# A change to a kernel

A Trainium2 kernel in raw Bass. Each change is traced through the code before it is run; then its result is given, and at the end why.

## The inputs

From the reference program:

~~~python
kernel_name = 'mk_gps_d1_gnn_r32_d4ed6f'
~~~

The reference program's inputs, by name, type and shape:

~~~text
x: float32 [3125, 256]
src: int32 [50000]
dst: int32 [50000]
L0_gnn_Wq: float32 [256, 256]
L0_gnn_bq: float32 [256]
L0_gnn_Wk: float32 [256, 256]
L0_gnn_bk: float32 [256]
L0_gnn_Wv: float32 [256, 256]
L0_gnn_bv: float32 [256]
L0_gnn_Wskip: float32 [256, 256]
L0_gnn_bskip: float32 [256]
L0_gnn_gamma: float32 [256]
L0_gnn_beta: float32 [256]
L0_mix_Wq: float32 [4, 256, 256]
L0_mix_Wk: float32 [4, 256, 256]
L0_mix_Wv: float32 [4, 256, 256]
L0_mix_Wo: float32 [4, 256, 256]
L0_mix_bo: float32 [4, 256]
L0_mix_ln1_g: float32 [4, 256]
L0_mix_ln1_b: float32 [4, 256]
L0_mix_W1: float32 [4, 256, 1024]
L0_mix_b1: float32 [4, 1024]
L0_mix_W2: float32 [4, 1024, 256]
L0_mix_b2: float32 [4, 256]
L0_mix_ln2_g: float32 [4, 256]
L0_mix_ln2_b: float32 [4, 256]
L0_ffn_attention_mask: float32 [8, 1, 1, 128]
L0_ffn_wr: float32 [256, 1]
L0_ffn_br: float32 [1]
L0_ffn_w1: float32 [256, 1024]
L0_ffn_b1: float32 [1024]
L0_ffn_w2: float32 [1024, 256]
L0_ffn_b2: float32 [256]
~~~

## The kernel

This version passes the check below. Parts that the changes do not touch are left out, as marked.

~~~python
import concourse.bass as bass
from concourse import mybir
from contextlib import ExitStack
F32 = mybir.dt.float32
I32 = mybir.dt.int32
ALU = mybir.AluOpType
ACT = mybir.ActivationFunctionType
AX = mybir.AxisListType
N, E, HID, HEADS, LAYERS, FF = 3125, 50000, 256, 8, 4, 1024
DH = HID // HEADS
P = 125
NT = N // P
G = 5
NG = NT // G
C = HID // 128
KC = FF // 128
EPP = E // P
T = 5
NB = EPP // T
VW = DH + 1
AW = HEADS * VW
TW = AW + HEADS
W7 = T + 2
KVW = HID + AW
NO_RUN = E
BIG = 1e30
EPS = 1e-5
GNN_SCALE = float(DH) ** -0.5
MIX_SCALE = float(DH) ** -0.25
CONSTS = 4 + 4
KEPT = max(1, int(0.5 * N)) - 1
RSQRT_SEED = float(0x5F3759DF)
class Order:
    def __init__(self, engine, sem):
        self.engine, self.sem, self.base, self.n = engine, sem, 0, 0
    def mark(self, instruction):
        self.n += 1
        instruction.then_inc(self.sem, 1)
        return self.n
    def need(self, n):
        self.engine.wait_ge(self.sem, self.base + n)
    def link(self, instruction):
        self.need(self.mark(instruction))
def gps_kernel(nc, A, out):
    ctx = ExitStack()
    with ctx:
        def sb(name, shape, dt=F32):
            return ctx.enter_context(nc.sbuf_tensor(name, shape, dt))
        def sem(name):
            return ctx.enter_context(nc.semaphore(name))
        def dram(name, shape):
            return nc.dram_tensor(name, shape, F32, kind="Internal").ap()
        kv_tab = dram("kv_tab", [N, KVW])
        q_tab = dram("q_tab", [N, HID])
        log = dram("log", [E + 2, TW])
        dst_tab = dram("dst_tab", [P, EPP])
        skip_d = dram("skip_d", [N, HID])
        xn_d = dram("xn_d", [N, HID])
        w_d = dram("w_d", [NT, P])
        xm = sb("xm", [P, NT, HID])
        qe = sb("qe", [P, NT, HID])
        kst = sb("kst", [P, NT, HID])
        vst = sb("vst", [P, NT, AW])
        vmix = vst[:, :, :].rearrange("p n (c f) -> p n c f", c=C)
        vgnn = vst[:, :, :].rearrange("p n (h f) -> p n h f", h=HEADS)
        KV = sb("KV", [P, 2, T, KVW])
        QWB = sb("QWB", [P, N])
        ring = QWB[:, 0:G * HID].rearrange("p (j f) -> p j f", j=G)
        Q = QWB[:, 0:2 * T * HID].rearrange("p (k t f) -> p k t f", k=2, t=T)
        S = sb("S", [P, 2, T, TW])
# ... lines 71 to 90 left out
        xh = sb("xh", [P, G, HID])
# ... lines 92 to 115 left out
        ident = sb("ident", [128, 128])
# ... lines 117 to 123 left out
        rstd = sb("rstd", [P, NT])
        nmr = sb("nmr", [P, NT])
# ... lines 126 to 129 left out
        kmx_b = sb("kmx_b", [P, HID])
        iota_row, lower = kmx[:, 0:P], kmx[:, P:2 * P]
# ... lines 132 to 136 left out
        BD = sb("BD", [128, C, 128])
        BDT = sb("BDT", [128, C, 128])
        dg = BDT
        hd = sb("hd", [P, TW])
        carried = hd[:, 0:AW]
        keys = sb("keys", [P, 4, HEADS])
        K2, V2 = w_o[0:HEADS, 0, 0:2 * P], w_o[0:HEADS, 1, 0:2 * P]
        F2, M2 = m_sb[0:HEADS, 0, 0:2 * P], m_sb[0:HEADS, 1, 0:2 * P]
        pen2 = BDT[0:HEADS, :, :].rearrange("h c n -> h (c n)")[:, 0:2 * P + 1]
        fac = sb("fac", [P, 2, HEADS])
        key_tile = sb("key_tile", [P, 2, NT])
        wcol = s40[:, 0:NT]
        wrow = kmx_b[0:NT, 0:P]
        cnt = BDT[0:P, :, :].rearrange("p c n -> p (c n)")[:, 0:3 * NT].rearrange("p (s n) -> p s n", s=3)
        kv_flat = KV[:, :, :, :].rearrange("p a t f -> p (a t f)")
        first_row = QWB[:, G * HID:G * HID + P]
        compared = kv_flat[:, 0:N].rearrange("p (n q) -> p n q", n=NT)
        dst_rows = kv_flat[:, 0:G * EPP].rearrange("p (j t) -> p j t", j=G)
        dst_junk = kv_flat[:, G * EPP:(G + 1) * EPP]
        fl = kv_flat[:, 0:G * TW].rearrange("p (j f) -> p j f", j=G)
        agg = QWB[:, 0:G * AW]
        mean = QWB[:, G * AW:G * AW + G * HID]
        dots = mean.rearrange("p (j f) -> p j f", j=G)
        junk = KV[:, :, :, :].rearrange("p a t f -> p (a t f)")[:, 0:N]
        bank = [ctx.enter_context(nc.psum_tensor(f"bank{i}", [128, 512], F32)) for i in range(8)]
        def psT(j):
            return bank[j % 2][:, 0:C * P].rearrange("p (c n) -> p c n", c=C)
        def psQ(j):
            return bank[2 + j % 2][0:P, 0:HID]
        def psKV(j):
            return bank[4 + j % 2][0:P, :]
        def psQK(j):
            return bank[2 + j % 2][0:P, :]
        def psVS(j):
            return bank[4 + j % 2][0:P, :]
        def psY(j):
            return bank[6 + j % 2][0:P, 0:HID]
        def psH(j, half):
            return bank[2 + 2 * (j % 2) + half][:, 0:4 * P].rearrange("p (k n) -> p k n", k=4)
        def psC(c):
            return bank[2 + c][:, 0:129]
        def psB(j):
            return bank[2 + j % 2][0:P, 0:AW]
        psX, psM = bank[7], bank[4]
# ... lines 181 to 185 left out
        xh_ready, pt_done, hT_ready = sem("xh_ready"), sem("transposed_plus_5"), sem("hT_ready_plus_2")
# ... lines 187 to 191 left out
        e_prep, e_gath, e_logits_used, e_used, e_logit, e_exp, e_state, e_scat, e_idx = (
            sem("edge_tables_ready"), [sem(f"gathered{k}") for k in range(2)],
            sem("queries_used_plus_2"), sem("keys_and_values_used_plus_2"),
            sem("logits_ready"), sem("weights_ready"), sem("sums_ready"), [sem(f"scattered{k}_plus_16") for k in range(2)],
            sem("indices_copied"))
# ... lines 197 to 205 left out
        h_done, hg_ok, y_done, y_free = sem("hidden_done"), sem("gelu_done_plus_1"), sem("ffn_done"), sem("ffn_read_plus_2")
        hd_in, hd_used = sem("first_runs_loaded"), sem("boundary_ready")
        b_t, b_k, b_m, b_f, b_d, b_e = sem("keys_transposed"), sem("keys_ready"), sem("maxima_found"), sem("maxima_transposed"), sem("factor_logits_ready"), sem("factors_ready")
        x_in, xn_in, skip_in = sem("x_reloaded"), sem("normalised_x_reloaded"), sem("skips_reloaded")
        f_run = [sem(f"runs_gathered{j}") for j in range(G)]
        f_used, oh_ok, oh_ps = sem("runs_summed_plus_5"), sem("onehots_ready"), sem("boundary_sums_plus_1")
        f_pre, f_gelu, f_xmx, x1_ok = sem("gnn_out_ready_plus_1"), sem("gnn_gelu_done"), sem("residuals_added"), sem("x1_normalised")
        y_norm, y_normed, x1_norm = sem("gnn_layer_norm_ready"), sem("gnn_rows_normalised"), sem("x1_layer_norm_ready")
        xx_ok = sem("x1_used")
        w_ok, w_t, w_row, w_st, w_b = sem("w_ready"), sem("w_transposed"), sem("w_row_ready"), sem("w_stored"), sem("w_spread")
        f_y, o_ok, o_st = sem("ffn_rows_ready"), sem("out_ready"), sem("out_stored")
        dve_order, act_order, pool_order = sem("dve_order"), sem("act_order"), sem("pool_order")
        x_v = A["x"].rearrange("(n p) f -> p n f", p=P)
        out_v = out.rearrange("(n p) f -> p n f", p=P)
        kv_v = kv_tab.rearrange("(n p) f -> p n f", p=P)
        q_v = q_tab.rearrange("(n p) f -> p n f", p=P)
        skip_v = skip_d.rearrange("(n p) f -> p n f", p=P)
        xn_v = xn_d.rearrange("(n p) f -> p n f", p=P)
        log_v = log[0:E, :].rearrange("(p t) f -> p t f", p=P)
        def row(v):
            return v.rearrange("(a n) -> a n", a=1)
        PER_LAYER = 3 * NT
        def w_a(L, i):
            return L * PER_LAYER + i + NT
        def w_c1(L, i):
            return L * PER_LAYER + i + 2 * NT
        def w_c2(L, i):
            return L * PER_LAYER + i + 3 * NT
        def w_f(i):
            return i + NT + LAYERS * PER_LAYER
        def settle(engine):
            engine.sem_inc(waited, 1)
        def groups(engine, body):
            with engine.Fori(0, NG - 1) as g:
                body(g, False)
            body(NG - 1, True)
        block = ctx.enter_context(nc.Block())
        @block.sync
        def _(sp):
            sp.dma_start(dst_i[:, :], A["dst"].rearrange("(p t) -> p t", p=P)).then_inc(s_dst, 16)
            for g in range(NG):
                sp.dma_start(xm[:, g * G:(g + 1) * G, :], x_v[:, g * G:(g + 1) * G, :]).then_inc(s_x[g], 16)
            for i, w in enumerate(("L0_gnn_Wq", "L0_gnn_Wk", "L0_gnn_Wv", "L0_gnn_Wskip")):
                sp.dma_start(w_big[:, :, i * HID:(i + 1) * HID], A[w].rearrange("(c k) n -> k c n", k=128)).then_inc(s_wg, 16)
            for i, b in enumerate(("L0_gnn_bq", "L0_gnn_bk", "L0_gnn_bv", "L0_gnn_bskip")):
                sp.dma_start(gnn_b[:, i * HID:(i + 1) * HID], row(A[b]).to_broadcast([P, HID])).then_inc(s_wg, 16)
            sp.dma_start(src_i[:, :], A["src"].rearrange("(p t) -> p t", p=P)).then_inc(s_idx, 16)
            sp.wait_ge(d_f, 1)
            sp.dma_start(dst_tab, dst_f[:, :]).then_inc(d_st, 16)
            for t, (g_, b_) in ((ln1, ("L0_mix_ln1_g", "L0_mix_ln1_b")), (ln2, ("L0_mix_ln2_g", "L0_mix_ln2_b"))):
                for i, v in enumerate((g_, b_)):
                    sp.dma_start(t[:, i, :, :], A[v].rearrange("l (c k) -> k l c", k=128), allow_slow_non_contiguous=True).then_inc(s_const, 16)
            sp.dma_start(b1_mix[:, :, :], A["L0_mix_b1"].rearrange("l (c k) -> k l c", k=128), allow_slow_non_contiguous=True).then_inc(s_const, 16)
            sp.dma_start(b1_ffn[:, :], A["L0_ffn_b1"].rearrange("(c k) -> k c", k=128), allow_slow_non_contiguous=True).then_inc(s_const, 16)
            sp.dma_start(b2_row[:, :], row(A["L0_ffn_b2"])).then_inc(s_const, 16)
            sp.dma_start(br_b[:, :], row(A["L0_ffn_br"]).to_broadcast([P, 1])).then_inc(s_const, 16)
            with sp.Fori(0, NG) as g:
                sp.wait_ge(gp_free, g * G + G + 2)
                settle(sp)
                sp.wait_ge(xh_copied, g * G + G + G)
                settle(sp)
                sp.dma_start(q_v[:, bass.ds(g * G, G), :], qe[:, bass.ds(g * G, G), :]).then_inc(gp_stored, 16)
                sp.dma_start(kv_v[:, bass.ds(g * G, G), 0:HID], kst[:, bass.ds(g * G, G), :]).then_inc(gp_stored, 16)
                sp.dma_start(kv_v[:, bass.ds(g * G, G), HID:KVW], vst[:, bass.ds(g * G, G), :]).then_inc(gp_stored, 16)
                sp.dma_start(xn_v[:, bass.ds(g * G, G), :], xm[:, bass.ds(g * G, G), :]).then_inc(gp_stored, 16)
                sp.dma_start(skip_v[:, bass.ds(g * G, G), :], ring[:, :, :]).then_inc(gp_stored, 16)
            with sp.Fori(0, LAYERS) as L:
                sp.wait_ge(ctx_done, L + 1)
                for i, w in enumerate(("L0_mix_Wq", "L0_mix_Wk", "L0_mix_Wv")):
                    sp.dma_start(w_qkv[:, :, i * HID:(i + 1) * HID], A[w][bass.ds(L, 1), :, :].rearrange("l (c k) n -> k (l c) n", k=128)).then_inc(s_wqkv, 16)
                sp.wait_ge(m_ok, L + 1)
                sp.dma_start(w_o[:, :, :], A["L0_mix_Wo"][bass.ds(L, 1), :, :].rearrange("l (c k) n -> k (l c) n", k=128)).then_inc(s_wo, 16)
                sp.dma_start(bo_b[:, :], A["L0_mix_bo"][bass.ds(L, 1), :].to_broadcast([DH, HID])).then_inc(s_wo, 16)
                sp.wait_ge(gp_done, NT)
                sp.wait_ge(y_free, L * NT + 2)
                sp.dma_start(w_big[:, :, :], A["L0_mix_W1"][bass.ds(L, 1), :, :].rearrange("l (c k) n -> k (l c) n", k=128)).then_inc(s_w1, 16)
                sp.dma_start(w_down[:, :, :], A["L0_mix_W2"][bass.ds(L, 1), :, :].rearrange("l (c k) n -> k (l c) n", k=128)).then_inc(s_w2, 16)
                sp.dma_start(b2_b[:, :], A["L0_mix_b2"][bass.ds(L, 1), :].to_broadcast([P, HID])).then_inc(s_w2, 16)
            sp.wait_ge(ctx_done, LAYERS + 1)
            for i, v in enumerate(("L0_gnn_gamma", "L0_gnn_beta")):
                sp.dma_start(vecs[:, i, :], row(A[v]).to_broadcast([P, HID])).then_inc(s_vec, 16)
            sp.dma_start(vecs[:, 2, :], A["L0_ffn_wr"].rearrange("n a -> a n").to_broadcast([P, HID])).then_inc(s_vec, 16)
            sp.dma_start(kst[:, :, :], xn_v).then_inc(xn_in, 16)
            sp.dma_start(vst[:, :, 0:HID], skip_v).then_inc(skip_in, 16)
            sp.wait_ge(at_free, LAYERS * NT + 2)
            sp.dma_start(qe[:, :, :], x_v).then_inc(x_in, 16)
            sp.wait_ge(y_free, LAYERS * NT + 2)
            sp.dma_start(w_big[:, :, :], A["L0_ffn_w1"].rearrange("(c k) n -> k c n", k=128)).then_inc(s_w1, 16)
            sp.dma_start(w_down[:, :, :], A["L0_ffn_w2"].rearrange("(c k) n -> k c n", k=128)).then_inc(s_w2, 16)
            sp.wait_ge(w_row, 1)
            sp.dma_start(w_d, wrow[:, :]).then_inc(w_st, 16)
            sp.wait_ge(w_st, 16)
            sp.dma_start(QWB[:, :], w_d.rearrange("n p -> (n p)").rearrange("(a f) -> a f", a=1).to_broadcast([P, N])).then_inc(w_b, 16)
            with sp.Fori(0, NG) as g:
                sp.wait_ge(o_ok, g + 1)
                sp.dma_start(out_v[:, bass.ds(g * G, G), :], vst[:, bass.ds(g * G, G), 0:HID]).then_inc(o_st, 16)
            sp.wait_ge(o_st, 16 * NG)
        @block.gpsimd
        def _(gp):
            order = Order(gp, pool_order)
            gp.memset(ident[:, :], 0.0).then_inc(gn, 1)
            gp.memset(ones[:, :], 1.0).then_inc(gn, 1)
            gp.memset(zeros[:, :], 0.0)
            gp.memset(hd[:, 0:AW], 0.0).then_inc(gn, 1)
            gp.memset(hd[:, AW:TW], -BIG).then_inc(gn, 1)
            gp.wait_ge(gn, 4)
            gp.iota(iota_tile[:, :], pattern=[[P, NT]], base=0, channel_multiplier=0, allow_small_or_imprecise_dtypes=True).then_inc(gn, 1)
            gp.iota(part_base[:, :], pattern=[[0, 1]], base=0, channel_multiplier=EPP, allow_small_or_imprecise_dtypes=True).then_inc(gn, 1)
            gp.iota(node[:, :], pattern=[[P, NT]], base=0, channel_multiplier=1, allow_small_or_imprecise_dtypes=True).then_inc(gn, 1)
            gp.affine_select(out=ident[:, :], in_=ident[:, :], compare_op=ALU.not_equal, fill=1.0, base=0,
                             pattern=[[-1, 128]], channel_multiplier=1).then_inc(gn, 1)
            def gather(b, k, between=None):
# ... lines 318 to 321 left out
                for t in range(T):
                    gp.indirect_dma_start(out=Q[:, k, t, :], out_offset=None, in_=q_tab,
                                          in_offset=bass.IndirectOffsetOnAxis(ap=idx[:, k, 1, t:t + 1], axis=0)).then_inc(e_gath[k], 16)
                if between:
                    between()
                gp.wait_ge(e_used, b + 1)
                settle(gp)
                for t in range(T):
                    gp.indirect_dma_start(out=KV[:, k, t, :], out_offset=None, in_=kv_tab,
                                          in_offset=bass.IndirectOffsetOnAxis(ap=idx[:, k, 0, t:t + 1], axis=0)).then_inc(e_gath[k], 16)
            def store(b, k):
                gp.wait_ge(e_state, b + 1)
                settle(gp)
                gp.dma_start(log_v[:, bass.ds(b * T, T), :], S[:, k, :, :]).then_inc(e_scat[k], 16)
# ... lines 336 to 355 left out
            PER = 2 * 2
            start = order.n
            def turn(r, more=True, between=None):
                order.base, order.n = start + r * PER, 0
                for k in range(2):
                    if more:
                        gather(2 * r + 2 + k, k, between if k == 0 else None)
                    store(2 * r + k, k)
            def bias(L, g):
                gp.wait_ge(xh_ready, w_c2(L, g * G + G - 1) + 1)
                settle(gp)
                for j in range(G):
                    ins = gp.tensor_tensor(xm[:, g * G + j, :], xm[:, g * G + j, :], b2_b[:, :], ALU.add)
                ins.then_inc(b2_ok, 1)
            def layer(L, more):
# ... lines 371 to 376 left out
                with gp.Fori(0, NG) as g:
                    for j in range(G):
                        i = g * G + j
                        gp.wait_ge(pt_done, w_c1(L, i) + 1)
                        settle(gp)
                        gp.tensor_tensor(xh[:, j, :].rearrange("p (h d) -> p h d", d=DH), qe[:, i, :].rearrange("p (h d) -> p h d", d=DH),
                                         qsum[:, bass.ds(i * HEADS, HEADS)].unsqueeze(2).to_broadcast([P, HEADS, DH]), ALU.mult).then_inc(xh_ready, 1)
                gp.wait_ge(s_w2, L * 32 + 32)
                settle(gp)
# ... lines 386 to 395 left out
                gp.wait_ge(e_scat[k], 16 + 16 * (NB // 2))
            gp.wait_ge(e_state, NB)
            gp.indirect_dma_start(out=hd[:, :], out_offset=None, in_=log,
                                  in_offset=bass.IndirectOffsetOnAxis(ap=end_i[:, NT:NT + 1], axis=0)).then_inc(hd_in, 16)
            gp.wait_ge(s_vec, 3 * 16)
            gp.wait_ge(y_free, LAYERS * NT + 2)
            gp.iota(iota_row[:, :], pattern=[[1, P]], base=0, channel_multiplier=0, allow_small_or_imprecise_dtypes=True).then_inc(gn, 1)
            gp.affine_select(out=lower[:, :], in_=ones[0:P, 0:P], compare_op=ALU.is_gt, fill=0.0, base=0,
                             pattern=[[-1, P]], channel_multiplier=1).then_inc(gn, 1)
            gp.wait_ge(x_in, 16)
            base = order.n
            with gp.Fori(0, NG) as g:
                order.base, order.n = base + g * 2, 0
                for j in range(G):
                    gp.wait_ge(f_used, g * G + j + 1)
                settle(gp)
                order.link(gp.tensor_copy(part_ring[:, :], end_i[:, bass.ds(g * G, G)]))
                settle(gp)
                for j in range(G):
                    gp.indirect_dma_start(out=fl[:, j, :], out_offset=None, in_=log,
                                          in_offset=bass.IndirectOffsetOnAxis(ap=part_ring[:, j:j + 1], axis=0)).then_inc(f_run[j], 16)
                rows = qe[:, bass.ds(g * G, G), :]
                order.link(gp.tensor_tensor(rows, rows, xm[:, bass.ds(g * G, G), :], ALU.add))
                settle(gp)
                gp.tensor_tensor(rows, rows, vecs[:, 1:2, :].to_broadcast([P, G, HID]), ALU.add).then_inc(f_xmx, 1)
                assert order.n == 2
        @block.vector
        def _(v):
            order = Order(v, dve_order)
            link, mark, need = order.link, order.mark, order.need
            total = [0]
            def enter(register, per):
                order.base, order.n = total[0] + register * per, 0
            def leave(turns, per):
                assert order.n == per, (order.n, per)
                total[0] += turns * per
                order.base, order.n = 0, total[0]
            def straight():
                total[0] = order.n
            def inv_std(n0, n):
                a, y, t = nr_v[:, 0:n], nr_i[:, 0:n].bitcast(F32), nr_t[:, 0:n]
                link(nc.vector.tensor_scalar(a, mv[:, bass.ds(n0, n), 1], EPS, None, ALU.add))
                link(nc.vector.tensor_scalar(nr_i[:, 0:n], nr_v[:, 0:n].bitcast(I32), -0.5, RSQRT_SEED, ALU.mult, ALU.add))
                for step in range(3):
                    link(nc.vector.tensor_tensor(t, y, y, ALU.mult))
                    link(nc.vector.tensor_tensor(t, t, a, ALU.mult))
                    link(nc.vector.tensor_scalar(t, t, -0.5, 1.5, ALU.mult, ALU.add))
                    link(nc.vector.tensor_tensor(rstd[:, bass.ds(n0, n)] if step == 2 else y, y, t, ALU.mult))
                link(nc.vector.scalar_tensor_tensor(out=nmr[:, bass.ds(n0, n)], in0=mv[:, bass.ds(n0, n), 0], scalar=-1.0,
                                                    in1=rstd[:, bass.ds(n0, n)], op0=ALU.mult, op1=ALU.mult))
            INV = 15
# ... lines 447 to 493 left out
            def aggregate(g):
                settle(v)
                for j in range(G):
                    n = mark(nc.vector.bn_aggr(mvs[:, j, :], bst[:, j, :]))
                need(n)
                settle(v)
                link(nc.vector.tensor_copy(mv[:, bass.ds(g * G, G), :], mvs[:, :, :]))
            def stats(g):
                for j in range(G):
                    n = mark(nc.vector.bn_stats(bst[:, j, :], xm[:, g * G + j, :]))
                need(n)
                aggregate(g)
# ... lines 506 to 512 left out
            def rows_of_x(i, j):
                v.wait_ge(pt_done, i + 1)
                v.wait_ge(xh_copied, i + 1)
                nc.vector.tensor_scalar(xh[:, j, :], xm[:, i, :], mv[:, i, 0:1], rstd[:, bass.ds(i, 1)],
                                        ALU.subtract, ALU.mult).then_inc(xh_ready, 1)
            for j in range(G):
                rows_of_x(j, j)
# ... lines 520 to 549 left out
            v.sem_inc(d_ok, 1)
            v.wait_ge(xh_ready, NT)
            mark(nc.vector.memset(mv[:, :, 0], 0.0))
            link(nc.vector.tensor_tensor(mv[:, :, 1], mv[:, :, 1], rstd[:, :], ALU.mult))
            link(nc.vector.tensor_tensor(mv[:, :, 1], mv[:, :, 1], rstd[:, :], ALU.mult))
            straight()
            def seven(t):
                return t.rearrange("p (h w) -> p h w", h=HEADS)
            def edge_logits(b, turn, k):
                prev = 1 - k
                v.wait_ge(e_gath[k], turn * (2 * T * 16) + 2 * T * 16)
                link(nc.vector.tensor_copy(sm[:, k, :], same[:, bass.ds(b * T, T)]))
                mark(nc.vector.tensor_scalar(seven(P7[:, 0:HEADS * W7])[:, :, 1:1 + T],
                                                   sm[:, k, :].unsqueeze(1).to_broadcast([P, HEADS, T]),
                                                   -1.0, BIG, ALU.add, ALU.mult))
                mark(nc.vector.tensor_copy(seven(L7[:, k, :])[:, :, 0], seven(M7[:, prev, :])[:, :, T]))
                link(nc.vector.tensor_tensor(Q[:, k, :, :], Q[:, k, :, :], KV[:, k, :, 0:HID], ALU.mult))
                link(nc.vector.tensor_reduce(out=seven(L7[:, k, :])[:, :, 1:1 + T].rearrange("p h t -> p t h"),
                                             in_=Q[:, k, :, :].rearrange("p t (h d) -> p t h d", d=DH), axis=AX.X, op=ALU.add))
                v.sem_inc(e_logits_used, 1)
                link(nc.vector.tensor_tensor_scan(F7[:, :], P7[:, 0:HEADS * W7], L7[:, k, :], initial=-BIG, op0=ALU.add, op1=ALU.max))
                link(nc.vector.tensor_tensor_scan(M7[:, k, ::-1], P7[:, 1:HEADS * W7 + 1][:, ::-1], F7[:, ::-1], initial=-BIG,
                                                  op0=ALU.add, op1=ALU.max))
                nc.vector.tensor_tensor(E7[:, k, :], L7[:, k, :], M7[:, k, :], ALU.subtract).then_inc(e_logit, 1)
            def edge_sums(b, turn, k):
                prev = 1 - k
                v.wait_ge(e_scat[k], turn * 16 + 16)
                v.wait_ge(e_exp, b + 1)
                w = seven(E7[:, k, :])
# ... lines 579 to 591 left out
            EDGE = 10 + T
            def edge_steps(turn):
                b = 2 * turn
                edge_logits(b, turn, 0)
                yield
                edge_sums(b, turn, 0)
                edge_logits(b + 1, turn, 1)
                yield
                edge_sums(b + 1, turn, 1)
                yield
            v.wait_ge(gp_stored, 5 * 16 * NG + 1)
            nc.vector.memset(vmix[:, :, :, 128:129], 1.0).then_inc(mix_start, 1)
            def residual(L, g, done, free, prepare=None):
                for j in range(G + 1):
                    i = g * G + j
                    if j < G:
                        v.wait_ge(done, L * NT + i + 1)
                        nc.vector.tensor_tensor(xm[:, i, :], psY(j), xm[:, i, :], ALU.add).then_inc(free, 1)
                        if prepare:
                            prepare(j)
# ... lines 612 to 631 left out
            LA = 2 * G + 2 * EDGE
            assert NB == LAYERS * 2 * NG * 2
            with v.Fori(0, LAYERS) as L:
                LAYER = (INV + 1) + NG * LA + 4 + (NG + 1) + 12 + NG * (1 + 2 * G) + INV + NG * (1 + 2 * G + 2 * EDGE)
                lbase = total[0] + L * LAYER
                used = [0]
                def part(register, per):
                    order.base, order.n = lbase + used[0] + register * per, 0
                def end_part(turns, per):
                    assert order.n == per, (order.n, per)
                    used[0] += turns * per
# ... lines 643 to 698 left out
                PER = 1 + 2 * G
# ... lines 700 to 707 left out
                PER = 1 + 2 * G + 2 * EDGE
# ... lines 709 to 713 left out
                    def logits(j):
                        if j in (1, 3):
                            edge_logits(2 * turn + j // 2, turn, j // 2)
# ... lines 717 to 764 left out
            with v.Fori(0, NG) as g:
# ... lines 766 to 784 left out
                link(nc.vector.tensor_tensor(mean.rearrange("p (x d) -> p x d", d=DH), heads(agg)[:, :, 0:DH],
                                             s40[:, :].unsqueeze(2).to_broadcast([P, G * HEADS, DH]), ALU.mult))
                nc.vector.tensor_tensor(rows_of(vst, g), rows_of(vst, g), mean.rearrange("p (j f) -> p j f", j=G), ALU.add).then_inc(f_pre, 1)
            leave(NG, per_group)
            v.wait_ge(xn_in, 16)
            def group_stats(g):
                settle(v)
                for j in range(G):
                    n = mark(nc.vector.bn_stats(bst[:, j, :], vst[:, g * G + j, 0:HID]))
                need(n)
                aggregate(g)
            per_group = 2 + 2 * G
            with v.Fori(0, NG) as g:
                enter(g, per_group)
                v.wait_ge(f_gelu, g + 1)
                settle(v)
                link(nc.vector.tensor_tensor(rows_of(vst, g), rows_of(vst, g), rows_of(kst, g), ALU.add))
                group_stats(g)
            leave(NG, per_group)
            inv_std(0, NT)
            v.sem_inc(y_norm, 1)
            straight()
            per_group = 3 + 2 * G
            with v.Fori(0, NG) as g:
                enter(g, per_group)
                v.wait_ge(y_normed, g * G + G)
                settle(v)
                link(nc.vector.tensor_tensor(rows_of(vst, g), rows_of(vst, g), vecs[:, 0:1, :].to_broadcast([P, G, HID]), ALU.mult))
                v.wait_ge(f_xmx, g + 1)
                settle(v)
                link(nc.vector.tensor_tensor(rows_of(vst, g), rows_of(vst, g), rows_of(qe, g), ALU.add))
                group_stats(g)
            leave(NG, per_group)
            inv_std(0, NT)
            v.sem_inc(x1_norm, 1)
            straight()
            per_group = G + 1
            with v.Fori(0, NG) as g:
                enter(g, per_group)
                v.wait_ge(x1_ok, g * G + G)
                settle(v)
                for j in range(G):
                    i = g * G + j
                    mark(nc.vector.scalar_tensor_tensor(out=dots[:, j, :], in0=kst[:, i, :], scalar=1.0, in1=vecs[:, 2, :],
                                                        op0=ALU.mult, op1=ALU.mult, accum_out=wcol[:, bass.ds(i, 1)]))
                link(nc.vector.tensor_tensor(rows_of(qe, g), rows_of(vst, g), rows_of(kst, g), ALU.add))
            leave(NG, per_group)
            v.sem_inc(xx_ok, 1)
            link(nc.vector.tensor_scalar(wcol[:, :], wcol[:, :], br_b[:, 0:1], None, ALU.add))
            v.sem_inc(w_ok, 1)
            v.wait_ge(w_t, 1)
            link(nc.vector.tensor_copy(wrow[:, :], psX[0:NT, 0:P]))
            v.sem_inc(w_row, 1)
            v.wait_ge(w_b, 16)
            link(nc.vector.memset(cnt[:, :, :], 0.0))
            for n in range(NT):
                w = wcol[:, n:n + 1]
                if n:
                    link(nc.vector.tensor_scalar(junk[:, 0:n * P], QWB[:, 0:n * P], w, 0.0, ALU.is_ge, ALU.add, accum_out=cnt[:, 0, n:n + 1]))
                link(nc.vector.tensor_scalar(junk[:, n * P:N], QWB[:, n * P:N], w, 0.0, ALU.is_gt, ALU.add, accum_out=cnt[:, 1, n:n + 1]))
                link(nc.vector.scalar_tensor_tensor(out=junk[:, n * P:(n + 1) * P], in0=QWB[:, n * P:(n + 1) * P], scalar=w, in1=lower[:, :],
                                                    op0=ALU.is_equal, op1=ALU.mult, accum_out=cnt[:, 2, n:n + 1]))
            link(nc.vector.tensor_tensor(cnt[:, 0, :], cnt[:, 0, :], cnt[:, 1, :], ALU.add))
            link(nc.vector.tensor_tensor(cnt[:, 0, :], cnt[:, 0, :], cnt[:, 2, :], ALU.add))
            link(nc.vector.scalar_tensor_tensor(out=wcol[:, :], in0=cnt[:, 0, :], scalar=float(KEPT) - 0.5, in1=wcol[:, :],
                                                op0=ALU.is_lt, op1=ALU.mult))
            with v.Fori(0, NG) as g:
                for j in range(G):
                    i = g * G + j
                    v.wait_ge(f_y, i + 3)
                    ins = nc.vector.scalar_tensor_tensor(out=vst[:, i, 0:HID], in0=vst[:, i, 0:HID], scalar=wcol[:, bass.ds(i, 1)],
                                                         in1=qe[:, i, :], op0=ALU.mult, op1=ALU.add)
                ins.then_inc(o_ok, 1)
        @block.scalar
        def _(act):
            order = Order(act, act_order)
            def turned(w, j, gain, shift):
                act.wait_ge(pt_done, w + 1 + G)
                if gain is None:
                    nc.scalar.activation(hT[:, j % 3, :, :], psT(j), ACT.Copy).then_inc(hT_ready, 1)
                else:
                    nc.scalar.activation(hT[:, j % 3, 0, :], psT(j)[:, 0, :], ACT.Identity, scale=gain[0], bias=shift[0])
                    nc.scalar.activation(hT[:, j % 3, 1, :], psT(j)[:, 1, :], ACT.Identity, scale=gain[1], bias=shift[1]).then_inc(hT_ready, 1)
            def normalised(w, i, j):
                act.wait_ge(pt_done, w + 1)
                settle(act)
                nc.scalar.activation(xh[:, j, :], xm[:, i, :], ACT.Identity, scale=rstd[:, bass.ds(i, 1)],
                                     bias=nmr[:, bass.ds(i, 1)]).then_inc(xh_ready, 1)
            def hidden(h0, i, j, function, bias):
                for half in range(2):
                    act.wait_ge(h_done, h0 + i * 2 + half + 1)
                    for k in range(4):
                        ins = nc.scalar.activation(hg[:, j % 2, 4 * half + k, :], psH(j, half)[:, k, :], function,
                                                   bias=bias[:, 4 * half + k:4 * half + k + 1])
                    ins.then_inc(hg_ok, 1)
            with act.Fori(0, NG) as g:
                for j in range(G):
                    i = g * G + j
                    act.wait_ge(xh_ready, i + 1)
                    nc.scalar.activation(xm[:, i, :], xh[:, j, :], ACT.Copy).then_inc(xh_copied, 1)
                    turned(i, j, None, None)
            def edge_weights(turn, k):
                act.wait_ge(e_logit, 2 * turn + k + 1)
                nc.scalar.activation(E7[:, k, :], E7[:, k, :], ACT.Exp, scale=GNN_SCALE).then_inc(e_exp, 1)
            act.wait_ge(s_const, 16 * CONSTS)
            act.wait_ge(mix_start, 1)
            with act.Fori(0, LAYERS) as L:
# ... lines 892 to 904 left out
                def projections(g, last):
                    for j in range(G):
# ... lines 907 to 910 left out
                        nc.scalar.activation(kst[:, i, :], psKV(j)[:, 0:HID], ACT.Copy)
                        nc.scalar.activation(vmix[:, i, :, 0:128], psKV(j)[:, HID:2 * HID].rearrange("p (c f) -> p c f", c=C), ACT.Copy).then_inc(qk_act, 1)
                        if not last:
                            normalised(w_a(L, i + G), i + G, j)
                        act.wait_ge(qsub, L * NT + i + 3)
                        nc.scalar.activation(qe[:, i, :], qe[:, i, :], ACT.Exp, scale=MIX_SCALE).then_inc(qexp, 1)
                        if j in (0, 2):
                            edge_weights(L * (2 * NG) + g, j // 2)
                groups(act, projections)
                with act.Fori(0, NG) as g:
                    for j in range(G):
                        act.wait_ge(kd, L * NT + g * G + j + 1)
                        nc.scalar.activation(ek[:, j, :], ek[:, j, :], ACT.Exp, scale=MIX_SCALE).then_inc(ek_ok, 1)
                with act.Fori(0, NG) as g:
                    for j in range(G):
# ... lines 926 to 931 left out
                def ffn(g, last):
                    for j in range(G):
                        i = g * G + j
                        if j + 1 < G or not last:
                            turned(w_c2(L, i + 1), (j + 1) % G, gain2, shift2)
                        hidden(L * (2 * NT), i, j, ACT.Gelu, cur_b1)
                        if not last:
                            normalised(w_c2(L, i + G), i + G, j)
                    for k in range(2):
                        edge_weights(L * (2 * NG) + NG + g, k)
                groups(act, ffn)
            act.wait_ge(b_d, 1)
            nc.scalar.activation(fac[:, :, :], fac[:, :, :], ACT.Exp, scale=GNN_SCALE).then_inc(b_e, 1)
            with act.Fori(0, NG) as g:
                act.wait_ge(f_pre, g + 2)
                settle(act)
                nc.scalar.activation(vst[:, bass.ds(g * G, G), 0:HID], vst[:, bass.ds(g * G, G), 0:HID], ACT.Gelu).then_inc(f_gelu, 1)
            for ready, out_rows, done in ((y_norm, vst, y_normed), (x1_norm, kst, x1_ok)):
                act.wait_ge(ready, 1)
                with act.Fori(0, NT) as i:
                    nc.scalar.activation(out_rows[:, i, 0:HID], vst[:, i, 0:HID], ACT.Identity, scale=rstd[:, bass.ds(i, 1)],
                                         bias=nmr[:, bass.ds(i, 1)]).then_inc(done, 1)
            act.wait_ge(x1_ok, NT)
            def copied(i, j):
                act.wait_ge(pt_done, w_f(i) + 1)
                nc.scalar.activation(xh[:, j, :], kst[:, i, :], ACT.Copy).then_inc(xh_ready, 1)
            for j in range(G):
                copied(j, j)
            turned(w_f(0), 0, None, None)
            def routed_ffn(g, last):
                for j in range(G):
                    i = g * G + j
                    if j + 1 < G or not last:
                        turned(w_f(i + 1), (j + 1) % G, None, None)
                    hidden(LAYERS * 2 * NT, i, j, ACT.Gelu_apprx_tanh, b1_ffn)
                    if not last:
                        copied(i + G, j)
                    if j:
                        ffn_rows(i - 1, j - 1)
                ffn_rows(g * G + G - 1, G - 1)
            def ffn_rows(i, j):
                act.wait_ge(xx_ok, 1)
                act.wait_ge(y_done, i + 1 + LAYERS * NT)
                nc.scalar.activation(vst[:, i, 0:HID], psY(j), ACT.Copy).then_inc(f_y, 1)
            groups(act, routed_ffn)
        @block.tensor
        def _(pe):
            mm = nc.tensor.matmul
            def room(sem, n, j):
                pe.wait_ge(sem, n + 1 + (j == 0))
            def turn(w, j):
                pe.wait_ge(xh_ready, w + 1)
                room(hT_ready, w, j)
                for c in range(C):
                    ins = nc.tensor.transpose(psT(j)[:, c, :], xh[:, j, c * 128:(c + 1) * 128], ident[0:P, 0:P])
                ins.then_inc(pt_done, 1)
            def ffn_up(i, j):
                for half in range(2):
                    for k in range(4):
                        for c in range(C):
                            ins = mm(psH(j, half)[:, k, :], w_big[:, c, (4 * half + k) * 128:(4 * half + k + 1) * 128], hT[:, j % 3, c, :],
                                     start=(c == 0), stop=(c == C - 1))
                    ins.then_inc(h_done, 1)
            def ffn_down(free, y0, h0, i, j, bias):
                room(free, y0 + i, j)
                if bias:
                    mm(psY(j), ones[0:1, 0:P], b2_row[0:1, :], start=True, stop=False)
                for half in range(2):
                    pe.wait_ge(hg_ok, h0 + i * 2 + half + 2)
                    for k in range(4 * half, 4 * half + 4):
                        ins = mm(psY(j), hg[:, j % 2, k, :], w_down[:, k, :], start=(k == 0 and not bias), stop=(k == KC - 1))
                ins.then_inc(y_done, 1)
            def ffn(w, free, y0, h0, bias):
                turn(w(0), 0)
                def up(i, j):
                    pe.wait_ge(hT_ready, w(i) + 3)
                    ffn_up(i, j)
                def group(g, last):
                    turn(w(g * G + 1), 1)
                    up(g * G, 0)
                    for j in range(G):
                        i = g * G + j
                        if j + 2 < G or (j + 2 == G and not last):
                            turn(w(i + 2), (j + 2) % G)
                        if j + 1 < G:
                            up(i + 1, j + 1)
                        ffn_down(free, y0, h0, i, j, bias)
                groups(pe, group)
            pe.wait_ge(gn, 8)
            pe.wait_ge(d_f, 1)
            mm(psX[0:P, 0:P], ends[:, 0:1].to_broadcast([P, P]), ident[0:P, 0:P], start=True, stop=True).then_inc(d_b, 1)
            pe.wait_ge(s_wg, 8 * 16)
            turn(0, 0)
            def gnn_group(g, last):
                for j in range(G):
                    i = g * G + j
                    if j + 1 < G or not last:
                        turn(i + 1, (j + 1) % G)
                    pe.wait_ge(hT_ready, i + 3)
                    room(gp_free, i, j)
                    for half, ps in enumerate((psQK(j), psVS(j))):
                        for c in range(C):
                            ins = mm(ps, hT[:, j % 3, c, :], w_big[:, c, half * 512:(half + 1) * 512], start=(c == 0), stop=(c == C - 1))
                    ins.then_inc(gp_done, 1)
            groups(pe, gnn_group)
            with pe.Fori(0, LAYERS) as L:
# ... lines 1038 to 1058 left out
                pe.wait_ge(km_dg, L + 1)
                mm(psX[0:P, 256:512], ones[:, 0:P], dg[:, :, :].rearrange("p c n -> p (c n)"), start=True, stop=True).then_inc(km_b, 1)
                for c in range(C):
                    mm(psC(c), zeros[:, 0:128], zeros[:, :], start=True, stop=False)
# ... lines 1063 to 1084 left out
                def attention(g, last):
                    for j in range(G):
                        i = g * G + j
                        if j + 1 < G or not last:
                            turn(w_c1(L, i + 1), (j + 1) % G)
                        pe.wait_ge(hT_ready, w_c1(L, i) + 3)
                        room(at_free, L * NT + i, j)
                        for c in range(C):
                            ins = mm(psY(j), hT[:, j % 3, c, :], m_sb[:, c, :], start=(c == 0), stop=(c == C - 1))
                        ins.then_inc(at_done, 1)
# ... lines 1095 to 1106 left out
            ins.then_inc(b_f, 1)
            pe.wait_ge(hd_used, 1)
            with pe.Fori(0, NG) as g:
                for j in range(G):
                    i = g * G + j
                    pe.wait_ge(oh_ok, i + 1)
                    pe.wait_ge(f_used, i + 4 + (j == 0))
                    mm(psB(j), onehots[:, j, 0, :], hd[:, 0:AW], start=True, stop=False)
                    mm(psB(j), onehots[:, j, 1, :], S[:, 1, T - 1, 0:AW], start=False, stop=True).then_inc(oh_ps, 1)
            pe.wait_ge(w_ok, 1)
            nc.tensor.transpose(psX[0:NT, 0:P], wcol[:, :], ident[0:P, 0:P]).then_inc(w_t, 1)
            pe.wait_ge(w_row, 1)
            pe.wait_ge(s_const, 16 * CONSTS)
            pe.wait_ge(s_w1, LAYERS * 16 + 16)
            pe.wait_ge(s_w2, LAYERS * 32 + 16)
            ffn(w_f, f_y, 0, LAYERS * 2 * NT, True)
INS = ["x", "src", "dst", "L0_gnn_Wq", "L0_gnn_bq", "L0_gnn_Wk", "L0_gnn_bk", "L0_gnn_Wv", "L0_gnn_bv", "L0_gnn_Wskip", "L0_gnn_bskip",
       "L0_gnn_gamma", "L0_gnn_beta", "L0_mix_Wq", "L0_mix_Wk", "L0_mix_Wv", "L0_mix_Wo", "L0_mix_bo", "L0_mix_ln1_g", "L0_mix_ln1_b",
       "L0_mix_W1", "L0_mix_b1", "L0_mix_W2", "L0_mix_b2", "L0_mix_ln2_g", "L0_mix_ln2_b", "L0_ffn_wr", "L0_ffn_br", "L0_ffn_w1",
       "L0_ffn_b1", "L0_ffn_w2", "L0_ffn_b2"]
def kernel(**inputs):
# ... lines 1128 to 1132 left out
    for name in INS:
        a = np.ascontiguousarray(inputs[name])
        arrays["in_" + name] = a
        aps[name] = nc.dram_tensor("in_" + name, a.shape, mybir.dt.from_np(a.dtype), kind="ExternalInput").ap()
    out = nc.dram_tensor("out", [N, HID], F32, kind="ExternalOutput").ap()
# ... lines 1138 to 1141 left out
~~~

## The check

Each version is built for the chip and then run in the instruction-level simulator with its race detector on. The run must end, and the outputs must be finite and agree with the reference within bounds. A version can fail by a data race, a semaphore race, a deadlock, NaN or inf, wrong values, a read of memory that it has not written, or a refusal by the build. The simulator fills memory that was never written with NaN and refuses most reads of bytes that still belong to an earlier tile. The race detector takes semaphore waits and drains, with what follows from them, as order. Queue order serves between TensorE's matmuls and transposes, except in the row-tile case below; on another engine it does not order a compute instruction's write after an earlier compute instruction's read, whatever the distance. It also counts as data races, when nothing orders them, two engines on one PSUM bank and 32-partition quadrant, reads included; two matmuls from different row tiles of one tiling mode into one bank and quadrant; and two Pool instructions in which different Q7 cores both read or both write the same 16 partitions, the cores being counted from each operand's start partition. A wait on an engine's compute instruction covers its earlier compute instructions. Most reads of SBUF or PSUM bytes last written under another tensor's name are refused, padding included.

## Change 1, to the kernel above

~~~diff
--- before.py
+++ after.py
@@ -56,7 +56,7 @@
         dst_tab = dram("dst_tab", [P, EPP])
         skip_d = dram("skip_d", [N, HID])
         xn_d = dram("xn_d", [N, HID])
-        w_d = dram("w_d", [NT, P])
+        w_d = dram("w_d", [P, NT])
         xm = sb("xm", [P, NT, HID])
         qe = sb("qe", [P, NT, HID])
         kst = sb("kst", [P, NT, HID])
@@ -146,7 +146,6 @@
         fac = sb("fac", [P, 2, HEADS])
         key_tile = sb("key_tile", [P, 2, NT])
         wcol = s40[:, 0:NT]
-        wrow = kmx_b[0:NT, 0:P]
         cnt = BDT[0:P, :, :].rearrange("p c n -> p (c n)")[:, 0:3 * NT].rearrange("p (s n) -> p s n", s=3)
         kv_flat = KV[:, :, :, :].rearrange("p a t f -> p (a t f)")
         first_row = QWB[:, G * HID:G * HID + P]
@@ -212,7 +211,7 @@
         f_pre, f_gelu, f_xmx, x1_ok = sem("gnn_out_ready_plus_1"), sem("gnn_gelu_done"), sem("residuals_added"), sem("x1_normalised")
         y_norm, y_normed, x1_norm = sem("gnn_layer_norm_ready"), sem("gnn_rows_normalised"), sem("x1_layer_norm_ready")
         xx_ok = sem("x1_used")
-        w_ok, w_t, w_row, w_st, w_b = sem("w_ready"), sem("w_transposed"), sem("w_row_ready"), sem("w_stored"), sem("w_spread")
+        w_ok, w_st, w_b = sem("w_ready"), sem("w_stored"), sem("w_spread")
         f_y, o_ok, o_st = sem("ffn_rows_ready"), sem("out_ready"), sem("out_stored")
         dve_order, act_order, pool_order = sem("dve_order"), sem("act_order"), sem("pool_order")
         x_v = A["x"].rearrange("(n p) f -> p n f", p=P)
@@ -292,10 +291,10 @@
             sp.wait_ge(y_free, LAYERS * NT + 2)
             sp.dma_start(w_big[:, :, :], A["L0_ffn_w1"].rearrange("(c k) n -> k c n", k=128)).then_inc(s_w1, 16)
             sp.dma_start(w_down[:, :, :], A["L0_ffn_w2"].rearrange("(c k) n -> k c n", k=128)).then_inc(s_w2, 16)
-            sp.wait_ge(w_row, 1)
-            sp.dma_start(w_d, wrow[:, :]).then_inc(w_st, 16)
+            sp.wait_ge(w_ok, 1)
+            sp.dma_start(w_d, wcol[:, :]).then_inc(w_st, 16)
             sp.wait_ge(w_st, 16)
-            sp.dma_start(QWB[:, :], w_d.rearrange("n p -> (n p)").rearrange("(a f) -> a f", a=1).to_broadcast([P, N])).then_inc(w_b, 16)
+            sp.dma_start(QWB[:, :], w_d.rearrange("p n -> (p n)").rearrange("(a f) -> a f", a=1).to_broadcast([P, N])).then_inc(w_b, 16)
             with sp.Fori(0, NG) as g:
                 sp.wait_ge(o_ok, g + 1)
                 sp.dma_start(out_v[:, bass.ds(g * G, G), :], vst[:, bass.ds(g * G, G), 0:HID]).then_inc(o_st, 16)
@@ -402,10 +401,9 @@
             gp.iota(iota_row[:, :], pattern=[[1, P]], base=0, channel_multiplier=0, allow_small_or_imprecise_dtypes=True).then_inc(gn, 1)
             gp.affine_select(out=lower[:, :], in_=ones[0:P, 0:P], compare_op=ALU.is_gt, fill=0.0, base=0,
                              pattern=[[-1, P]], channel_multiplier=1).then_inc(gn, 1)
-            gp.wait_ge(x_in, 16)
             base = order.n
             with gp.Fori(0, NG) as g:
-                order.base, order.n = base + g * 2, 0
+                order.base, order.n = base + g, 0
                 for j in range(G):
                     gp.wait_ge(f_used, g * G + j + 1)
                 settle(gp)
@@ -414,11 +412,14 @@
                 for j in range(G):
                     gp.indirect_dma_start(out=fl[:, j, :], out_offset=None, in_=log,
                                           in_offset=bass.IndirectOffsetOnAxis(ap=part_ring[:, j:j + 1], axis=0)).then_inc(f_run[j], 16)
+            gp.wait_ge(x_in, 16)
+            gp.wait_ge(y_free, LAYERS * NT + 2)
+            with gp.Fori(0, NG) as g:
+                order.base, order.n = base + NG + g, 0
                 rows = qe[:, bass.ds(g * G, G), :]
                 order.link(gp.tensor_tensor(rows, rows, xm[:, bass.ds(g * G, G), :], ALU.add))
                 settle(gp)
                 gp.tensor_tensor(rows, rows, vecs[:, 1:2, :].to_broadcast([P, G, HID]), ALU.add).then_inc(f_xmx, 1)
-                assert order.n == 2
         @block.vector
         def _(v):
             order = Order(v, dve_order)
@@ -557,12 +558,12 @@
                 return t.rearrange("p (h w) -> p h w", h=HEADS)
             def edge_logits(b, turn, k):
                 prev = 1 - k
-                v.wait_ge(e_gath[k], turn * (2 * T * 16) + 2 * T * 16)
                 link(nc.vector.tensor_copy(sm[:, k, :], same[:, bass.ds(b * T, T)]))
                 mark(nc.vector.tensor_scalar(seven(P7[:, 0:HEADS * W7])[:, :, 1:1 + T],
                                                    sm[:, k, :].unsqueeze(1).to_broadcast([P, HEADS, T]),
                                                    -1.0, BIG, ALU.add, ALU.mult))
                 mark(nc.vector.tensor_copy(seven(L7[:, k, :])[:, :, 0], seven(M7[:, prev, :])[:, :, T]))
+                v.wait_ge(e_gath[k], turn * (2 * T * 16) + 2 * T * 16)
                 link(nc.vector.tensor_tensor(Q[:, k, :, :], Q[:, k, :, :], KV[:, k, :, 0:HID], ALU.mult))
                 link(nc.vector.tensor_reduce(out=seven(L7[:, k, :])[:, :, 1:1 + T].rearrange("p h t -> p t h"),
                                              in_=Q[:, k, :, :].rearrange("p t (h d) -> p t h d", d=DH), axis=AX.X, op=ALU.add))
@@ -804,9 +805,8 @@
             inv_std(0, NT)
             v.sem_inc(y_norm, 1)
             straight()
-            per_group = 3 + 2 * G
-            with v.Fori(0, NG) as g:
-                enter(g, per_group)
+            per_group = 3 + 2 * G + INV
+            def x1_group(g):
                 v.wait_ge(y_normed, g * G + G)
                 settle(v)
                 link(nc.vector.tensor_tensor(rows_of(vst, g), rows_of(vst, g), vecs[:, 0:1, :].to_broadcast([P, G, HID]), ALU.mult))
@@ -814,13 +814,9 @@
                 settle(v)
                 link(nc.vector.tensor_tensor(rows_of(vst, g), rows_of(vst, g), rows_of(qe, g), ALU.add))
                 group_stats(g)
-            leave(NG, per_group)
-            inv_std(0, NT)
-            v.sem_inc(x1_norm, 1)
-            straight()
-            per_group = G + 1
-            with v.Fori(0, NG) as g:
-                enter(g, per_group)
+                inv_std(g * G, G)
+                v.sem_inc(x1_norm, 1)
+            def weights_group(g):
                 v.wait_ge(x1_ok, g * G + G)
                 settle(v)
                 for j in range(G):
@@ -828,21 +824,30 @@
                     mark(nc.vector.scalar_tensor_tensor(out=dots[:, j, :], in0=kst[:, i, :], scalar=1.0, in1=vecs[:, 2, :],
                                                         op0=ALU.mult, op1=ALU.mult, accum_out=wcol[:, bass.ds(i, 1)]))
                 link(nc.vector.tensor_tensor(rows_of(qe, g), rows_of(vst, g), rows_of(kst, g), ALU.add))
-            leave(NG, per_group)
-            v.sem_inc(xx_ok, 1)
+                v.sem_inc(xx_ok, 1)
+            enter(0, per_group)
+            x1_group(0)
+            leave(1, per_group)
+            with v.Fori(0, NG - 1) as g:
+                enter(g, per_group + G + 1)
+                x1_group(g + 1)
+                weights_group(g)
+            leave(NG - 1, per_group + G + 1)
+            enter(0, G + 1)
+            weights_group(NG - 1)
+            leave(1, G + 1)
             link(nc.vector.tensor_scalar(wcol[:, :], wcol[:, :], br_b[:, 0:1], None, ALU.add))
             v.sem_inc(w_ok, 1)
-            v.wait_ge(w_t, 1)
-            link(nc.vector.tensor_copy(wrow[:, :], psX[0:NT, 0:P]))
-            v.sem_inc(w_row, 1)
             v.wait_ge(w_b, 16)
             link(nc.vector.memset(cnt[:, :, :], 0.0))
+            weights = QWB[:, :].rearrange("q (p n) -> q n p", n=NT)
+            unused = junk.rearrange("q (n p) -> q n p", n=NT)
             for n in range(NT):
                 w = wcol[:, n:n + 1]
                 if n:
-                    link(nc.vector.tensor_scalar(junk[:, 0:n * P], QWB[:, 0:n * P], w, 0.0, ALU.is_ge, ALU.add, accum_out=cnt[:, 0, n:n + 1]))
-                link(nc.vector.tensor_scalar(junk[:, n * P:N], QWB[:, n * P:N], w, 0.0, ALU.is_gt, ALU.add, accum_out=cnt[:, 1, n:n + 1]))
-                link(nc.vector.scalar_tensor_tensor(out=junk[:, n * P:(n + 1) * P], in0=QWB[:, n * P:(n + 1) * P], scalar=w, in1=lower[:, :],
+                    link(nc.vector.tensor_scalar(unused[:, 0:n, :], weights[:, 0:n, :], w, 0.0, ALU.is_ge, ALU.add, accum_out=cnt[:, 0, n:n + 1]))
+                link(nc.vector.tensor_scalar(unused[:, n:NT, :], weights[:, n:NT, :], w, 0.0, ALU.is_gt, ALU.add, accum_out=cnt[:, 1, n:n + 1]))
+                link(nc.vector.scalar_tensor_tensor(out=unused[:, n, :], in0=weights[:, n, :], scalar=w, in1=lower[:, :],
                                                     op0=ALU.is_equal, op1=ALU.mult, accum_out=cnt[:, 2, n:n + 1]))
             link(nc.vector.tensor_tensor(cnt[:, 0, :], cnt[:, 0, :], cnt[:, 1, :], ALU.add))
             link(nc.vector.tensor_tensor(cnt[:, 0, :], cnt[:, 0, :], cnt[:, 2, :], ALU.add))
@@ -946,18 +951,26 @@
                 act.wait_ge(f_pre, g + 2)
                 settle(act)
                 nc.scalar.activation(vst[:, bass.ds(g * G, G), 0:HID], vst[:, bass.ds(g * G, G), 0:HID], ACT.Gelu).then_inc(f_gelu, 1)
-            for ready, out_rows, done in ((y_norm, vst, y_normed), (x1_norm, kst, x1_ok)):
-                act.wait_ge(ready, 1)
-                with act.Fori(0, NT) as i:
-                    nc.scalar.activation(out_rows[:, i, 0:HID], vst[:, i, 0:HID], ACT.Identity, scale=rstd[:, bass.ds(i, 1)],
+            act.wait_ge(y_norm, 1)
+            with act.Fori(0, NT) as i:
+                nc.scalar.activation(vst[:, i, 0:HID], vst[:, i, 0:HID], ACT.Identity, scale=rstd[:, bass.ds(i, 1)],
+                                     bias=nmr[:, bass.ds(i, 1)]).then_inc(y_normed, 1)
+            def normalised_x1(g, i, j):
+                act.wait_ge(x1_norm, g + 1)
+                act.wait_ge(pt_done, w_f(i) + 1)
+                settle(act)
+                for rows, done in ((xh[:, j, :], xh_ready), (kst[:, i, :], x1_ok)):
+                    nc.scalar.activation(rows, vst[:, i, 0:HID], ACT.Identity, scale=rstd[:, bass.ds(i, 1)],
                                          bias=nmr[:, bass.ds(i, 1)]).then_inc(done, 1)
-            act.wait_ge(x1_ok, NT)
-            def copied(i, j):
-                act.wait_ge(pt_done, w_f(i) + 1)
-                nc.scalar.activation(xh[:, j, :], kst[:, i, :], ACT.Copy).then_inc(xh_ready, 1)
             for j in range(G):
-                copied(j, j)
+                normalised_x1(0, j, j)
             turned(w_f(0), 0, None, None)
+            def ffn_rows(g, j):
+                i = g * G + j
+                act.wait_ge(xx_ok, g + 1)
+                act.wait_ge(y_done, i + 1 + LAYERS * NT)
+                settle(act)
+                nc.scalar.activation(vst[:, i, 0:HID], psY(j), ACT.Copy).then_inc(f_y, 1)
             def routed_ffn(g, last):
                 for j in range(G):
                     i = g * G + j
@@ -965,14 +978,10 @@
                         turned(w_f(i + 1), (j + 1) % G, None, None)
                     hidden(LAYERS * 2 * NT, i, j, ACT.Gelu_apprx_tanh, b1_ffn)
                     if not last:
-                        copied(i + G, j)
+                        normalised_x1(g + 1, i + G, j)
                     if j:
-                        ffn_rows(i - 1, j - 1)
-                ffn_rows(g * G + G - 1, G - 1)
-            def ffn_rows(i, j):
-                act.wait_ge(xx_ok, 1)
-                act.wait_ge(y_done, i + 1 + LAYERS * NT)
-                nc.scalar.activation(vst[:, i, 0:HID], psY(j), ACT.Copy).then_inc(f_y, 1)
+                        ffn_rows(g, j - 1)
+                ffn_rows(g, G - 1)
             groups(act, routed_ffn)
         @block.tensor
         def _(pe):
@@ -1113,9 +1122,6 @@
                     pe.wait_ge(f_used, i + 4 + (j == 0))
                     mm(psB(j), onehots[:, j, 0, :], hd[:, 0:AW], start=True, stop=False)
                     mm(psB(j), onehots[:, j, 1, :], S[:, 1, T - 1, 0:AW], start=False, stop=True).then_inc(oh_ps, 1)
-            pe.wait_ge(w_ok, 1)
-            nc.tensor.transpose(psX[0:NT, 0:P], wcol[:, :], ident[0:P, 0:P]).then_inc(w_t, 1)
-            pe.wait_ge(w_row, 1)
             pe.wait_ge(s_const, 16 * CONSTS)
             pe.wait_ge(s_w1, LAYERS * 16 + 16)
             pe.wait_ge(s_w2, LAYERS * 32 + 16)
~~~

### Trace

1. The hunks, in order.
 - `w_d` changes from `[NT, P]` to `[P, NT]`; `wrow` (a view of `kmx_b`) and semaphores `w_t`, `w_row` go.
 - SP waits `w_ok`, stores `wcol`, and broadcasts `w_d` as "(p n)" into `QWB`.
 - Pool: the run gathers and the residual sums into `qe` become two loops; `x_in` moves between them, with a `y_free` wait; the `pool_order` bases change.
 - `edge_logits`: the `e_gath[k]` wait moves below three instructions on `sm`, `P7`, `L7`.
 - Vector: `x1_group` and `weights_group` are pipelined; `inv_std` runs per group; `x1_norm` and `xx_ok` count groups.
 - Vector ranking: strided views `weights` and `unused`; the copy from `psX` goes.
 - Scalar: `normalised_x1` writes `xh` and `kst` from `vst`; `ffn_rows` waits `xx_ok >= g + 1`.
 - Tensor: the `w_ok` wait, the transpose into `psX` and the `w_row` wait go.

2. Storage of the weights. `wcol[p, n]` is node n*125+p. Stored in rows of 25, flattened "p n", `QWB[q, p*25+n]` holds that node. `weights = "q (p n) -> q n p"` gives `weights[q, n, p]` with steps 1 and 25: the same element that the old `QWB[:, n*P+p]` held. For n=0 the `is_gt` count covers blocks 0..24 and block 0 takes the tie term; for n=12, `0:12` with `is_ge`, `12:25` with `is_gt`; for n=24, `0:24` and `24:25`. The operands of the tie term are `weights[:, n, :]`, `lower` and `unused[:, n, :]`, all [125, 125]. The counts match the former ones.

3. Are the strided operands legal? The later dims stay inside a row of 3125, all SBUF fp32, with partitions in dim 0. The `[P,1]` `accum_out` now follows a 3-D pattern. The Trainium skill does not say that an accumulator output sums over one free dim only; the per-partition sum of all elements streamed is the natural reading, though it is a new form here. `unused` writes the same 3125 columns as `junk`, and every instruction is linked.

4. SP ordering. The add of `br_b` into `wcol` is linked before `v.sem_inc(w_ok, 1)`, and that link also covers the accumulator marks. SP waits `w_ok`, stores, waits `w_st >= 16`, then broadcasts. The skill's DMA page says only the full completion count means the data landed, and 16 is waited for. Vector overwrites `wcol` only after `w_b`. Does anything still use `QWB`? `dots` lies there, and its last writer precedes the linked add. Closed.

5. Pool. In loop one, trip g makes one mark: base+g, need base+g+1. Trips 0, 2 and 4 wait for base+1, +3 and +5. Loop two starts at base+NG=base+5 and needs base+6 to base+10. The counts are consecutive, so dropping the assertion hides nothing. What did `x_in` protect in loop one? `fl` is in `KV`, whose use is covered by `e_state, NB`, and `y_free` had been waited before the iota. Only `qe` needs `x_in`, and it is waited before `rows` is touched. `vecs` was covered by `s_vec`. Can it deadlock? The gathers need `f_used` from Vector; Vector reaches `f_xmx` only in `x1_group`, after all run groups. No cycle.

6. `lower` and `iota_row` are written by Pool before loop one. The linked `tensor_copy` on Pool covers them before the gathers that raise `f_run`, and `f_xmx` comes later still. Vector's late read of `lower` follows `f_xmx`.

7. `edge_logits`. The early writes are `sm[:, k, :]`, `P7` and `L7[:, k, ..., 0]`. Is any write-after-read exposed on Vector? The `sm` copy is linked, and a wait on it covers every earlier Vector instruction, so the `P7` and `L7` writes follow anything unlinked at the end of `edge_sums`. For `sm[:, k]`, the readers are batch b-2's; in `edge_steps` the links of batch b-1's `edge_logits` lie between, and in the FFN half, where both `edge_logits` come before `edge_sums`, `edge_sums` links its own reads of `sm`. The subtraction reading `L7[:, k]` is further covered by `e_exp` in `edge_sums`. Q and KV are first read after the moved wait. The count stays 7 marks. Part of `edge_sums` is left out, those links with it. The initialisers of `M7` and `P7` are not printed either; nothing shown makes `e_gath` their order.

8. Vector mark counts. `x1_group`: 2 links, then 5+5+1 in `group_stats`/`aggregate`, i.e. 13, then `inv_std` 2+3*4+1=15; total 28 = `3 + 2 * G + INV`. `weights_group` makes 5+1=6. The first enter/leave adds 28, the loop 4*34, the tail 6. All assertions hold and the bases join up.

9. Per-group `rstd` and `nmr`. While Vector rewrites rows of group g, is Scalar still reading them for the first normalisation? `v.wait_ge(y_normed, g * G + G)` covers rows up to 5g+4: waits of 5, 15 and 25 for g=0, 2, 4. Scalar's second use waits `x1_norm >= g+1`, raised after the linked `nmr` write. The `mv`, `bst` and `nr_*` scratch is all linked.

10. Scalar buffers. `kst[:, i, :]` is overwritten after `x1_norm`; its earlier reader, the sum with `rows_of(kst, g)`, ended before `y_norm`. `xh[:, j]` is freed by `pt_done >= w_f(i)+1`: with the 5 preloaded that means transpose w-5 is done. At i=0..4 it needs w_f(0)+1..+5, and earlier turns give w_f(0)+5.

11. `ffn_rows` overwrites `vst[:, i]`, which Scalar itself reads in `normalised_x1`. Queue order does not cover this. The chain: both reads precede or are the instruction raising `x1_ok`; `weights_group(g)` waits `x1_ok >= 5g+5`; its linked read of `vst` precedes `xx_ok`; Scalar waits `xx_ok >= g+1`. So g=0, 2, 4 wait for 1, 3, 5, and the stream supplies exactly those. The final output loop reads `vst` after `f_y >= i+3` and `qe` from linked sums.

12. Cycles among Scalar, Vector and Tensor. `normalised_x1(g+1)` in `routed_ffn(g)` needs `x1_norm >= g+2`, i.e. `x1_group(g+1)`, which stands behind `weights_group(g-1)`, needing only `x1_ok >= 5g`, raised for group g-1 before. `ffn_rows(g, 0)` needs `weights_group(g)`, needing `x1_ok` of group g, raised in the previous routed group (or the prologue for g=0). For g=4 no `normalised_x1` is made and `weights_group(4)` follows the loop. Vector does not wait `f_y` until after `w_b`, and SP's queue reaches `w_ok` after its weight loads. No cycle.

13. Tensor without `w_ok`. What did that wait carry? `psH` uses banks 2..5, and `psB` in banks 2, 3 is read by Vector. `turn` waits `xh_ready`, raised after `x1_norm >= 1`, which follows all run groups, hence all `psB` reads. `ffn_up` comes after `hT_ready`, so after Scalar too. Banks 6, 7: `psX` loses its late user; earlier Vector reads precede `x1_norm`. `w_big` and `w_down` wait `s_w1`, `s_w2`, both issued by SP before its `w_ok` wait. `f_y` counts per `psY` buffer are unchanged.

14. Weighing: no fault is met. The riskiest access is Scalar's write of `vst[:, i, 0:HID]` during the pipelined tail, closed by `act.wait_ge(xx_ok, g + 1)` behind `v.wait_ge(x1_ok, g * G + G)`. Residual doubt lies in the 3-D operands with `accum_out` and in the unprinted initialisers of the edge buffers. A pass is forecast.

Verdict before the run: it passes the check (chance of passing: 86 in 100).

### Result

The version passed the check.

## Why change 1 passed

A near version deadlocked:

~~~text
DeadlockException: Deadlock detected!
simulate(): machine quiescent with 8 timeline(s) still parked — deadlock:
  Core 0: ACT waits for PE, PE waits for DVE, DVE waits for ACT.
  The program has branches, so an instruction said to be still to come may never run.
  Core 0: ACT is stuck at I-5012 (Activation, kernel.py:871): transposed_plus_5 (Sem117) is 330 and must be >= 331. PE I-6594 (Matmult, kernel.py:997) would add 1, but comes 5 instructions after I-6586, where PE is stuck; 9 more instructions would add to it.
[cut]
~~~

From that version to this one (the hunks that bear on the fault; 3 others are left out):

~~~diff
--- before.py
+++ after.py
@@ -293,8 +292,8 @@
             sp.dma_start(w_big[:, :, :], A["L0_ffn_w1"].rearrange("(c k) n -> k c n", k=128)).then_inc(s_w1, 16)
             sp.dma_start(w_down[:, :, :], A["L0_ffn_w2"].rearrange("(c k) n -> k c n", k=128)).then_inc(s_w2, 16)
-            sp.wait_ge(w_row, 1)
-            sp.dma_start(w_d, wrow[:, :]).then_inc(w_st, 16)
+            sp.wait_ge(w_ok, 1)
+            sp.dma_start(w_d, wcol[:, :]).then_inc(w_st, 16)
             sp.wait_ge(w_st, 16)
-            sp.dma_start(QWB[:, :], w_d.rearrange("n p -> (n p)").rearrange("(a f) -> a f", a=1).to_broadcast([P, N])).then_inc(w_b, 16)
+            sp.dma_start(QWB[:, :], w_d.rearrange("p n -> (p n)").rearrange("(a f) -> a f", a=1).to_broadcast([P, N])).then_inc(w_b, 16)
             with sp.Fori(0, NG) as g:
                 sp.wait_ge(o_ok, g + 1)
@@ -840,15 +839,14 @@
             link(nc.vector.tensor_scalar(wcol[:, :], wcol[:, :], br_b[:, 0:1], None, ALU.add))
             v.sem_inc(w_ok, 1)
-            v.wait_ge(w_t, 1)
-            link(nc.vector.tensor_copy(wrow[:, :], psX[0:NT, 0:P]))
-            v.sem_inc(w_row, 1)
             v.wait_ge(w_b, 16)
             link(nc.vector.memset(cnt[:, :, :], 0.0))
+            weights = QWB[:, :].rearrange("q (p n) -> q n p", n=NT)
+            unused = junk.rearrange("q (n p) -> q n p", n=NT)
             for n in range(NT):
                 w = wcol[:, n:n + 1]
                 if n:
-                    link(nc.vector.tensor_scalar(junk[:, 0:n * P], QWB[:, 0:n * P], w, 0.0, ALU.is_ge, ALU.add, accum_out=cnt[:, 0, n:n + 1]))
-                link(nc.vector.tensor_scalar(junk[:, n * P:N], QWB[:, n * P:N], w, 0.0, ALU.is_gt, ALU.add, accum_out=cnt[:, 1, n:n + 1]))
-                link(nc.vector.scalar_tensor_tensor(out=junk[:, n * P:(n + 1) * P], in0=QWB[:, n * P:(n + 1) * P], scalar=w, in1=lower[:, :],
+                    link(nc.vector.tensor_scalar(unused[:, 0:n, :], weights[:, 0:n, :], w, 0.0, ALU.is_ge, ALU.add, accum_out=cnt[:, 0, n:n + 1]))
+                link(nc.vector.tensor_scalar(unused[:, n:NT, :], weights[:, n:NT, :], w, 0.0, ALU.is_gt, ALU.add, accum_out=cnt[:, 1, n:n + 1]))
+                link(nc.vector.scalar_tensor_tensor(out=unused[:, n, :], in0=weights[:, n, :], scalar=w, in1=lower[:, :],
                                                     op0=ALU.is_equal, op1=ALU.mult, accum_out=cnt[:, 2, n:n + 1]))
             link(nc.vector.tensor_tensor(cnt[:, 0, :], cnt[:, 0, :], cnt[:, 1, :], ALU.add))
@@ -1125,7 +1123,4 @@
                     mm(psB(j), onehots[:, j, 0, :], hd[:, 0:AW], start=True, stop=False)
                     mm(psB(j), onehots[:, j, 1, :], S[:, 1, T - 1, 0:AW], start=False, stop=True).then_inc(oh_ps, 1)
-            pe.wait_ge(w_ok, 1)
-            nc.tensor.transpose(psX[0:NT, 0:P], wcol[:, :], ident[0:P, 0:P]).then_inc(w_t, 1)
-            pe.wait_ge(w_row, 1)
             pe.wait_ge(s_const, 16 * CONSTS)
             pe.wait_ge(s_w1, LAYERS * 16 + 16)
~~~

The place most likely to break was the queue of the Tensor engine once the tail is pipelined. Scalar's `normalised_x1(g + 1, i + G, j)` and `ffn_rows(g, j)` now alternate with Vector's `x1_group` and `weights_group`, so Tensor's routed FFN has to run while Vector is still making `wcol`.

The near version kept `pe.wait_ge(w_ok, 1)` ahead of that FFN. `w_ok` is raised only after `weights_group(NG - 1)`, which waits `x1_ok` for all 25 tiles. Scalar raises `x1_ok` in `normalised_x1` after `act.wait_ge(pt_done, w_f(i) + 1)`. For i = 0, `w_f(0)` is 25 + 4·75 = 325; five are preloaded, so the waits of the first group are 326 to 330, and 331 (i = 5, or `turned(w_f(0), ...)`, which waits 325 + 1 + 5) needs the FFN's first transpose. The message shows exactly that: `transposed_plus_5` is 330 and must be >= 331, with Tensor parked before the transpose, waiting for Vector, and Vector waiting for Scalar.

The passing version deletes the three Tensor lines. The weights reach `QWB` through `sp.wait_ge(w_ok, 1)`, a wait on SP, which no FFN step needs. The rule comes from the code and the message: a wait holds up everything behind it on its queue.

The trace in hindsight. Steps 12 and 13 decided it: no cycle remains among Scalar, Vector and Tensor, and the removed `w_ok` wait protected nothing else. Step 12 did not name the cycle that the removal breaks.

Step 12 says "`x1_ok >= 5g`, raised for group g-1 before": `weights_group(g-1)` waits (g-1)·5 + 5 = 5g, correct. Step 8's 28 and 6 recount correctly.

Step 10's "At i=0..4 it needs w_f(0)+1..+5, and earlier turns give w_f(0)+5" is right in its counts: the message's 330 is that value.

Step 13 rests partly on left-out Vector lines for the `psB` reads, step 7 on the unprinted initialisers of `M7` and `P7`. The pass settles, for the simulator, the 3-D operands with `accum_out` and the unprinted initialisers; it settles nothing about the chip.

To carry over. When a serial tail is turned into a pipeline across engines, check each wait that stands on an engine's queue ahead of the pipelined work: if its increment needs a result of that work, the queue deadlocks.
